# A change to a kernel

A Trainium2 kernel in Tile for eight cores. Each change is traced through the code before it is run; then its result is given, and at the end why.

## The inputs

From the reference program:

~~~python
kernel_name = 'mk_xattn_ffn_d2_seqx_r8_aa58ba'
~~~

The reference program's inputs, by name, type and shape, before any split over the cores:

~~~text
x: bfloat16 [16, 128, 256]
ctx_2048: bfloat16 [16, 128, 256]
mask_Bx1x2048_fk1: bfloat16 [16, 1, 256]
L0_xattn_ssm_kernel: bfloat16 [16, 256]
L0_xattn_D: bfloat16 [16]
L0_ffn_wa: bfloat16 [256, 16]
L0_ffn_rg: bfloat16 [16, 256, 128]
L0_ffn_rgb: bfloat16 [16, 128]
L0_ffn_rw1: bfloat16 [16, 256, 128]
L0_ffn_rb1: bfloat16 [16, 128]
L0_ffn_rw2: bfloat16 [16, 128, 256]
L0_ffn_rb2: bfloat16 [16, 256]
L0_ffn_sg: bfloat16 [2, 256, 128]
L0_ffn_sgb: bfloat16 [2, 128]
L0_ffn_sw1: bfloat16 [2, 256, 128]
L0_ffn_sb1: bfloat16 [2, 128]
L0_ffn_sw2: bfloat16 [2, 128, 256]
L0_ffn_sb2: bfloat16 [2, 256]
L1_xattn_Wq: bfloat16 [128, 128]
L1_xattn_bq: bfloat16 [128]
L1_xattn_Wk: bfloat16 [128, 128]
L1_xattn_bk: bfloat16 [128]
L1_xattn_Wv: bfloat16 [128, 128]
L1_xattn_bv: bfloat16 [128]
L1_ffn_W_fc: bfloat16 [1024, 256]
L1_ffn_W_proj: bfloat16 [256, 1024]
~~~

## The kernel

This version passes the check below. Parts that the changes do not touch are left out, as marked.

~~~python
import concourse.bass as bass
from concourse import mybir
BF = mybir.dt.bfloat16
F32 = mybir.dt.float32
FH = mybir.dt.float16
TSC = 1.0 / 32.0
EUL = 2.718281828459045
ALU = mybir.AluOpType
ACTF = mybir.ActivationFunctionType
AX = mybir.AxisListType
ALLG = [list(range(8))]
NEG = 1.0e6
BIG = 1.0e18
SCL = 8.0 ** -0.5
def input_shard_spec():
    B = ("core_a", "core_b", "hbm")
    return {
        "x": (B, None, None),
        "ctx_2048": (B, None, None),
        "mask_Bx1x2048_fk1": (B, None, None),
        "L1_ffn_W_fc": (B, None),
        "L1_ffn_W_proj": (None, B),
    }
def _ap(ap, dims, off=0):
    return bass.AP(ap.tensor, ap.offset + off, [list(ap.ap[0])] + [list(d) for d in dims])
class Bank:
    def __init__(self):
        self.users, self.tile, self.left = [], None, 0
    def f32(self, *shape):
        return self._v(self.tile, shape)
    def as_(self, dt, *shape):
        return self._v(self.tile.bitcast(dt), shape)
    def _v(self, ap, shape):
        n = 1
        for d in shape:
            n *= d
        ap = ap[:, 0:n]
        if len(shape) == 1:
            return ap
        names = [f"a{i}" for i in range(len(shape))]
        return ap.rearrange("p (" + " ".join(names) + ") -> p " + " ".join(names), **{n_: d for n_, d in zip(names, shape)})
class Op:
    __slots__ = ("eng", "dur", "fn", "deps", "succ", "alloc", "banks", "prio", "ready", "need", "idx", "lat", "bias", "start", "cls", "name", "mode")
class Plan:
    CROSS, SAME = 100.0, 127.0
    CAPS = {"x0": 3, "x1": 2, "S": 3, "E": 2, "F": 2}
    def __init__(self):
        self.ops, self.keys, self.bias = [], {}, 0.0
    def add(self, eng, dur, fn, r=(), w=(), a=(), alloc=(), after=(), lat=0.0, cls=None, mode="f"):
        o = Op()
        o.cls, o.mode, o.name = cls, mode, [k for k in tuple(w) + tuple(a) if isinstance(k, str)]
        o.eng, o.dur, o.fn, o.alloc, o.idx, o.lat, o.bias = eng, float(dur), fn, tuple(alloc), len(self.ops), lat, self.bias
        deps = set(after)
        for k in r:
            st = self.keys.setdefault(k, [[], [], []])
            deps.update(st[1])
            st[2].append(o)
        for k in a:
            st = self.keys.setdefault(k, [[], [], []])
            deps.update(st[0])
            deps.update(st[2])
            st[1].append(o)
        for k in w:
            st = self.keys.setdefault(k, [[], [], []])
            deps.update(st[1])
            deps.update(st[2])
            self.keys[k] = [[o], [o], []]
        deps.discard(o)
        o.deps, o.succ, o.need, o.ready = list(deps), [], len(deps), 0.0
        for d in deps:
            d.succ.append(o)
        o.banks = tuple(k for k in tuple(r) + tuple(w) + tuple(a) if isinstance(k, Bank))
        for b in set(o.banks):
            b.users.append(o)
            b.left += 1
        self.ops.append(o)
        return o
    def order(self, nbanks):
        for o in reversed(self.ops):
            o.prio = o.dur + o.lat + max([s_.prio + (self.SAME if s_.eng == o.eng else self.CROSS) for s_ in o.succ], default=0.0)
        for o in self.ops:
            o.prio = 1.0e6 - o.idx if o.eng == "D" else o.prio + o.bias
        free = [(0.0, i) for i in range(nbanks)]
        clock, pend = {}, {}
        for o in self.ops:
            clock.setdefault(o.eng, 0.0)
            pend.setdefault(o.eng, [])
            if o.need == 0:
                pend[o.eng].append(o)
        def pick(n):
            return sorted(free)[:n]
        res, flight, xfer = [], [], 0.0
        bar = next(o for o in self.ops if "scr" in o.name)
        waiting = {bar}
        pmode = "f"
        held = {c: 0 for c in self.CAPS}
        self.occ = [[] for _ in range(nbanks)]
        left = len(self.ops)
        while left:
            best = None
            for e, lst in pend.items():
                if not lst:
                    continue
                cand = []
                for o in lst:
                    if e == "D" and o.idx > bar.idx and bar in waiting:
                        continue
                    t = max(clock[e], o.ready)
                    if o.alloc:
                        if len(free) < len(o.alloc) or (o.cls and held[o.cls] >= self.CAPS[o.cls]):
                            continue
                        got = pick(len(o.alloc))
                        if got is None:
                            continue
                        t = max([t] + [x[0] for x in got])
                    cand.append((t, o))
                if not cand:
                    continue
                t, o = min(cand, key=lambda c: (c[0], -c[1].prio, c[1].idx))
                while True:
                    near = [c for c in cand if c[1].prio > o.prio and c[0] <= t + 60.0 + (0.6 * o.dur if c[1].prio > o.prio + 2000.0 else 0.0)]
                    if not near:
                        break
                    t, o = max(near, key=lambda c: (c[1].prio, -c[1].idx))
                if best is None or t < best[0]:
                    best = (t, o)
            assert best is not None, "no operation can run"
            t, o = best
            pend[o.eng].remove(o)
            if o.alloc:
                got = pick(len(o.alloc))
                for b, x in zip(o.alloc, got):
                    free.remove(x)
                    b.tile = x[1]
                    b.t0, b.cls = t, o.cls
                    if o.cls:
                        held[o.cls] += 1
            if o.eng == "T":
                if o.mode != pmode:
                    o.dur += 109.0
                pmode = o.mode
            end = t + o.dur
# ... lines 143 to 167 left out
        res.sort(key=lambda o: (o.start, o.idx))
        return res
def kernel(tc, ins, outs):
    nc = tc.nc
    V, S, G, T = nc.vector, nc.scalar, nc.gpsimd, nc.tensor
# ... lines 173 to 175 left out
    with ExitStack() as es:
        cp = es.enter_context(tc.tile_pool(name="cp", bufs=1))
        ps = es.enter_context(tc.tile_pool(name="ps", bufs=1, space=bass.MemoryType.PSUM))
        dr = es.enter_context(tc.tile_pool(name="dr", bufs=1, space=bass.MemoryType.DRAM))
        P = Plan()
        NB = 6
        def ct(shape, dt, name):
            return cp.tile(shape, dt, name=name)
        def dve(dur, fn, **k):
            return P.add("V", dur, fn, **k)
        def act(dur, fn, **k):
            return P.add("S", dur, fn, **k)
        def pool(dur, fn, **k):
            return P.add("G", dur, fn, **k)
        def pe(dur, fn, **k):
            return P.add("T", dur, fn, **k)
        def dma(nbytes, dst, src, w, r=()):
            return P.add("D", max(nbytes / 330.0, 70.0), lambda: nc.sync.dma_start(out=dst, in_=src), w=w, r=r, lat=2000.0)
        def dmas(dst, src, w, nb=8192):
            return dma(nb, dst, src, w)
        xs = ct([128, 2, 256], BF, "xs")
# ... lines 197 to 199 left out
        scr = dr.tile([16, 384], BF, name="scr")
        cscr = dr.tile([16, 128], BF, name="cscr")
# ... lines 202 to 217 left out
        wmap = {}
        def load_chunk(kind, st, n):
            nm = f"{kind}{st}"
            g_t = ct([128, n, 2, 128], BF, "wg" + nm)
            u_t = ct([128, n, 2, 128], BF, "wu" + nm)
            d_t = ct([128, n, 256], BF, "wd" + nm)
            for t_, key in ((g_t, "g"), (u_t, "w1")):
                src = ins[f"L0_ffn_{kind}{key}"][st:st + n]
                dma(65536 * n, t_[:].rearrange("p e k f -> p e (k f)"), src.rearrange("e (p k) f -> p e (k f)", k=2), [key + nm])
            dma(65536 * n, d_t[:], ins[f"L0_ffn_{kind}w2"][st:st + n].rearrange("e f d -> f e d"), ["w2" + nm])
            for j in range(n):
                e = st + j + (2 if kind == "r" else 0)
                wmap[e] = (g_t, u_t, d_t, j, nm)
# ... lines 231 to 241 left out
        WA = ct([128, 2, 16], BF, "WA")
# ... lines 243 to 261 left out
        for i in range(8, 16, 4):
            load_chunk("r", i, 4)
        ident = ct([128, 128], BF, "ident")
        identh = ct([128, 128], FH, "identh")
        id32 = ct([128, 128], FH, "id32")
        ones = ct([128, 512], BF, "ones")
        nhalf = ct([128, 1], F32, "nhalf")
        eul = ct([128, 16], F32, "eul")
        sel = ct([128, 16, 128], BF, "sel")
        acc = ps.tile([128, 2, 256], F32, name="acc")
        avt = ps.tile([128, 2, 256], F32, name="avt")
        banks = [ps.tile([128, 512], F32, name=f"bank{i}")[:, :] for i in range(NB)]
        P.bias = 60000.0
        pool(130, lambda: G.memset(ident[:], 0.0), w=["ident"])
        pool(300, lambda: G.affine_select(out=ident[:], in_=ident[:], compare_op=ALU.not_equal, fill=1.0, base=0,
                                          pattern=[[-1, 128]], channel_multiplier=1), w=["ident"])
        dve(102, lambda: V.tensor_copy(identh[:], ident[:]), r=["ident"], w=["identh"])
        dve(102, lambda: V.tensor_scalar(id32[:], ident[:], 1.0 / TSC, None, ALU.mult), r=["ident"], w=["id32"])
        dve(300, lambda: V.memset(ones[:], 1.0), w=["ones"])
        dve(20, lambda: V.memset(nhalf[:], -0.5), w=["nhalf"])
        P.bias = 0.0
        dve(20, lambda: V.memset(eul[:], EUL), w=["eul"])
        e0 = ct([128, 128], BF, "e0")
        dve(50, lambda: V.memset(e0[:], 0.0), w=["e0"])
# ... lines 286 to 294 left out
        gtab = [act(1283, lambda: S.preload_act_table_set("gelu_and_others"), w=["table"])]
        def layernorm(src, skey, dst, dkey, psum=True, on_act=False):
            st = ct([128, 6], F32, "st" + dkey)
            mv = ct([128, 2], F32, "mv" + dkey)
            rs = ct([128, 2], F32, "rs" + dkey)
            dve(333, lambda: V.bn_stats(st[:], src), r=[skey], w=["st" + dkey])
            dve(75, lambda: V.bn_aggr(mv[:], st[:]), r=["st" + dkey], w=["mv" + dkey])
            dve(69, lambda: V.tensor_scalar(rs[:, 0:1], mv[:, 1:2], 1e-5, None, ALU.add), r=["mv" + dkey], w=["rs" + dkey])
            pool(505, lambda: G.tensor_tensor(rs[:, 1:2], rs[:, 0:1], nhalf[:], ALU.pow), r=["nhalf"], w=["rs" + dkey])
            if on_act:
                nb = ct([128, 1], F32, "nb" + dkey)
                dve(69, lambda: V.scalar_tensor_tensor(nb[:], mv[:, 0:1], -1.0, rs[:, 1:2], ALU.mult, ALU.mult),
                    r=["rs" + dkey, "mv" + dkey], w=["nb" + dkey])
                return act(490, lambda: S.activation(dst, src, ACTF.Identity, bias=nb[:], scale=rs[:, 1:2]),
                           r=[skey, "rs" + dkey, "nb" + dkey], w=[dkey])
            return dve(452 if psum else 256, lambda: V.tensor_scalar(dst, src, mv[:, 0:1], rs[:, 1:2], ALU.subtract, ALU.mult),
                       r=[skey, "rs" + dkey, "mv" + dkey], w=[dkey])
# ... lines 312 to 316 left out
        dve(202, lambda: V.tensor_copy(cr[:], _ap(cs[:], [[256, 2], [128, 2], [-1, 128]], 127)), r=["cs"], w=["cr"])
        def to_l(src, skeys, dst, dkey, lb, second):
            bk = Bank()
            def f():
                for b in range(2):
                    T.transpose(bk.as_(FH, 2, 128)[:, b, :], src[:, b, lb * 128:(lb + 1) * 128], identh[:])
# ... lines 323 to 333 left out
                def f(mb=mb, b=b):
                    base = ce[:, mb, b, :, :]
                    in0 = _ap(base, [[16, 16], [0, 8], [1, 8]])
                    in1 = _ap(base, [[16, 16], [1, 8], [1, 8]])
                    V.tensor_tensor(kv[:, mb, :, b, :].rearrange("p h (d i) -> p h d i", d=8), in0, in1, ALU.mult)
                dve(602, f, r=[f"ce{mb}a", f"ce{mb}b"], w=[f"kv{mb}{b}"])
        P.bias = 4000.0
# ... lines 341 to 344 left out
        P.bias = 0.0
# ... lines 346 to 351 left out
                def f(hq=hq, lb=lb, bk=bk):
                    yp = bk.f32(4, 2, 64)
                    for hh in range(4):
                        h = hq * 4 + hh
                        o = yp[:, hh, :, :]
                        if lb == 0:
                            T.matmul(o, lhsT=Tt[:, h, 0:128], rhs=kv[:, 0, h, :, :], start=True, stop=True)
                        else:
                            T.matmul(o, lhsT=Tt[:, h, 128:256], rhs=kv[:, 0, h, :, :], start=True, stop=False)
                            T.matmul(o, lhsT=Tt[:, h, 0:128], rhs=kv[:, 1, h, :, :], start=False, stop=True)
# ... lines 362 to 370 left out
        for b in range(2):
            for lb in range(2):
                for hf in range(2):
                    def f(b=b, lb=lb, hf=hf):
                        in0 = ys[:, lb, 8 * hf:8 * hf + 8, b, :].rearrange("p h (d j) -> p d h j", d=8)
                        in1 = _ap(qe[:, lb, b, 8 * hf:8 * hf + 8, :], [[1, 8], [16, 8], [1, 8]])
                        V.tensor_tensor(P1[:, b, lb, :, 8 * hf:8 * hf + 8, :], in0, in1, ALU.mult)
                    dve(335, f, r=[f"ys{lb}{2 * hf}", f"ys{lb}{2 * hf + 1}", f"qe{lb}a", f"qe{lb}b"], w=[f"P1{b}{lb}{hf}"])
                def f(b=b, lb=lb):
                    for d in range(8):
                        T.matmul(acc[:, b, lb * 128:(lb + 1) * 128], lhsT=P1[:, b, lb, d, :, :].rearrange("p h j -> p (h j)"),
                                 rhs=id32[:], start=False, stop=(lb == 1 and d == 7), skip_group_check=True)
# ... lines 383 to 386 left out
        def f(bkb=bkb):
            for q in range(9):
                T.transpose(bkb.as_(BF, 9, 4)[:, q, :], rows[:, q, :], ident[0:4, 0:4])
        pe(300, f, r=["rowsg0", "rowsg1", "rowsb10", "rowsb11", "ident"], w=[bkb], alloc=[bkb])
        dve(110, lambda bkb=bkb: V.tensor_copy(bc[:], bkb.as_(BF, 9, 4)), r=[bkb], w=["bc"])
        bk = Bank()
        pe(60, lambda bk=bk: T.transpose(bk.as_(BF, 4), mblk[:], ident[0:4, 0:4]), r=["mblk", "ident"], w=[bk], alloc=[bk])
        dve(80, lambda bk=bk: V.tensor_copy(colb[:], bk.as_(BF, 4)), r=[bk], w=["colb"])
        ind = ct([128, 2, 128], BF, "ind")
        pool(241, lambda: G.memset(ind[:], 0.0), w=["ind"])
        pool(300, lambda: G.affine_select(out=ind[:], in_=ind[:], compare_op=ALU.not_equal, fill=1.0, base=0,
                                          pattern=[[-1, 2], [0, 128]], channel_multiplier=1), w=["ind"])
        xn = ct([128, 2, 256], FH, "xn")
# ... lines 400 to 402 left out
        cb = ct([128, 2, 16, 128], BF, "cb")
        pr = ct([128, 2, 2, 16], F32, "pr")
        m8 = ct([128, 2, 8], F32, "m8")
        rp = ct([128, 2, 16], F32, "rp")
        cmb = ct([128, 2, 18], BF, "cmb")
        dve(20, lambda: V.memset(cmb[:, :, 0:2], 1.0), w=["cmbo"])
        dsum = ct([128, 2, 2], F32, "dsum")
        def moe_in(b):
            k_ = lambda n: f"{n}{b}"
            layernorm(acc[:, b, :], f"acc{b}", xn[:, b, :], k_("xn"))
            bk, bl, bm = Bank(), Bank(), Bank()
            def f():
                for k in range(2):
                    T.transpose(bk.as_(FH, 2, 128)[:, k, :], xn[:, b, :].rearrange("p (d k) -> p k d", k=2)[:, k, :], identh[:])
            pe(220, f, r=[k_("xn"), "identh"], w=[bk], alloc=[bk])
            act(264, lambda: S.copy(xnT[:, b, :, :], bk.as_(FH, 2, 128)), r=[bk], w=[k_("xnT")])
            def f():
                for k in range(2):
                    T.matmul(bl.f32(16), lhsT=xnT[:, b, k, :], rhs=WA[:, k, :], start=(k == 0), stop=(k == 1))
            pe(60, f, r=[k_("xnT"), "WA"], w=[bl], alloc=[bl])
            dve(81, lambda: V.tensor_scalar(pr[:, b, 1, :], bl.f32(16), -1.0, None, ALU.mult), r=[bl], w=[k_("pr1")])
            pool(2893, lambda: G.tensor_tensor(pr[:, b, 1, :], eul[:], pr[:, b, 1, :], ALU.pow), r=["eul"], w=[k_("pr1")])
            dve(77, lambda: V.tensor_scalar(pr[:, b, 1, :], pr[:, b, 1, :], 1.0, None, ALU.add), w=[k_("pr1")])
            dve(169, lambda: V.reciprocal(pr[:, b, 0, :], pr[:, b, 1, :]), r=[k_("pr1")], w=[k_("pr0")])
            dve(85, lambda: V.max(m8[:, b, :], pr[:, b, 0, :]), r=[k_("pr0")], w=[k_("m8")])
            dve(69, lambda: V.tensor_tensor(dsum[:, b, 0:1], m8[:, b, 0:1], m8[:, b, 1:2], ALU.add), r=[k_("m8")], w=[k_("ds")])
            dve(20, lambda: V.memset(m8[:, b, 2:8], -1.0), w=[k_("m8")])
            dve(85, lambda: V.match_replace(out=rp[:, b, :], in_to_replace=m8[:, b, :], in_values=pr[:, b, 0, :], imm_value=0.0),
                r=[k_("m8"), k_("pr0")], w=[k_("rp")])
            dve(85, lambda: V.tensor_tensor(pr[:, b, 0, :], pr[:, b, 0, :], rp[:, b, :], ALU.subtract), r=[k_("rp")], w=[k_("pr0")])
            dve(75, lambda: V.reciprocal(dsum[:, b, 1:2], dsum[:, b, 0:1]), w=[k_("ds")])
            dve(80, lambda: V.tensor_scalar(cmb[:, b, 2:18], pr[:, b, 0, :], dsum[:, b, 1:2], None, ALU.mult),
                r=[k_("pr0"), k_("ds"), "cmbo"], w=[k_("cmb")])
            pe(70, lambda: T.transpose(bm.as_(BF, 128)[0:18, :], cmb[:, b, :], ident[:]), r=[k_("cmb"), "ident"], w=[bm], alloc=[bm])
            dve(131, lambda: V.tensor_copy(cT[0:18, b, :], bm.as_(BF, 128)[0:18, :]), r=[bm], w=[k_("cT")])
            P.bias -= 14000.0
            if b:
                c_ = cscr[:]
                dma(4096, c_, cT[2:18, 1, :], ["cscr"], ["cT1"])
                dma(524288, cb[:, 1, :, :], bass.AP(c_.tensor, c_.offset, [[0, 128], [128, 16], [1, 128]]), [f"cb1{q}" for q in range(4)], ["cscr"])
            for q in range(0 if b else 4):
                bq = Bank()
                def f(q=q, bq=bq):
                    for j in range(4):
                        T.matmul(bq.f32(4, 128)[:, j, :], lhsT=sel[:, q * 4 + j, :], rhs=cT[:, b, :], start=True, stop=True)
                pe(300, f, r=[k_("cT"), "sel"], w=[bq], alloc=[bq])
                if q == 3 and b == 0:
                    dve(600, lambda q=q, bq=bq: V.tensor_copy(cb[:, b, q * 4:q * 4 + 4, :], bq.f32(4, 128)), r=[bq], w=[f"cb{b}{q}"])
                else:
                    act(478, lambda q=q, bq=bq: S.copy(cb[:, b, q * 4:q * 4 + 4, :], bq.f32(4, 128)), r=[bq], w=[f"cb{b}{q}"])
            pe(131, lambda: T.matmul(acc[:, b, :], lhsT=identh[:], rhs=xn[:, b, :], start=False, stop=False, skip_group_check=True),
               r=[k_("xn"), "identh"], a=[f"acc{b}"])
            pe(131, lambda: T.matmul(acc[:, b, :], lhsT=cT[:, b, :], rhs=b2r[:], start=False, stop=False, skip_group_check=True),
               r=[k_("cT"), "b2r0", "b2r1"], a=[f"acc{b}"])
        gelus = []
        def expert_pair(b, q):
# ... lines 459 to 464 left out
            def f():
                if b:
                    T.matmul(bk.f32(2, 256)[:, 1, :], lhsT=urow[:, q, :], rhs=ind[:].rearrange("k i t -> k (i t)"), start=True, stop=False,
                             skip_group_check=True)
                for gu, t_ in ((1, u_t), (0, g_t)):
                    for i in range(2):
                        for k in range(2):
                            T.matmul(bk.f32(2, 2, 128)[:, gu, i, :], lhsT=t_[:, j + i, k, :], rhs=xnT[:, b, k, :],
                                     start=(k == 0 and not (b and gu)), stop=(k == 1), skip_group_check=(b == 1))
# ... lines 474 to 476 left out
            for i in range(2):
                gelus.append(act(251, lambda i=i: S.activation(ge[:, i, :], bk.f32(2, 2, 128)[:, 0, i, :], ACTF.Gelu, bias=bc[:, q, i:i + 1]),
                                 r=[bk, "bc"], w=[f"ge{nmk}{i}"], after=gtab))
                if b == 0:
                    dve(263, lambda i=i: V.scalar_tensor_tensor(y0[:, i, :], bk.f32(2, 2, 128)[:, 1, i, :], bc[:, q, 2 + i:3 + i], ge[:, i, :],
                                                                ALU.add, ALU.mult),
                        r=[bk, "bc", f"ge{nmk}{i}"], w=[f"{yk}{nmk}{i}"])
            if b:
                dve(335, lambda: V.tensor_tensor(y0[:], bk.f32(2, 2, 128)[:, 1, :, :], ge[:], ALU.mult),
                    r=[bk, f"ge{nmk}0", f"ge{nmk}1"], w=[f"{yk}{nmk}0", f"{yk}{nmk}1"])
            if q:
                gate = lambda eng: eng.tensor_tensor(yc[:], y0[:], cb[:, b, e0 - 2:e0, :], ALU.mult)
                kw = dict(r=[f"y0{nmk}0", f"y0{nmk}1", f"cb{b}{(e0 - 2) // 4}"], w=[f"yc{nmk}0", f"yc{nmk}1"])
                if b or q % 2:
                    pool(625, lambda: gate(G), **kw)
                else:
                    dve(202, lambda: gate(V), **kw)
            for i in range(2):
                pe(131, lambda i=i: T.matmul(acc[:, b, :], lhsT=yc[:, i, :], rhs=d_t[:, j + i, :], start=False, stop=False,
                                             skip_group_check=True),
                   r=[f"yc{nmk}{i}", "w2" + nm], a=[f"acc{b}"])
        WvT = ct([128, 128], BF, "WvT")
        WqA = ct([128, 2, 4, 2, 16], BF, "WqA")
        WkA = ct([128, 2, 4, 2, 16], BF, "WkA")
# ... lines 501 to 505 left out
        Ks = ct([128, 2, 2, 256], BF, "Ks")
        Kv = ct([128, 2, 4, 2, 256], BF, "Kv")
        Vp = ct([128, 4, 4, 4, 32], BF, "Vp")
        Op = ct([128, 4, 32], BF, "Op")
        rr = lambda t_, p: t_[:, p, :, :, :].rearrange("c g v j -> c (g v j)")
        def attn_prep():
            for i, t_ in enumerate((WqA, WkA, bqA, bkA)):
                pool(240, lambda t_=t_: G.memset(t_[:], 0.0), w=[("WqA", "WkA", "bqA", "bkA")[i]])
            for i in range(4):
                pool(455, lambda i=i: G.memset(Vp[:, i, :, :, :], 0.0), w=[f"Vp{i}"])
            bk = Bank()
            def f():
                for i in range(3):
                    T.transpose(bk.as_(BF, 3, 128)[:, i, :], wqkv[:, i, :], ident[:])
            pe(320, f, r=["wqkv0", "wqkv1", "wqkv2", "ident"], w=[bk], alloc=[bk])
            act(160, lambda: S.copy(WvT[:], bk.as_(BF, 3, 128)[:, 2, :]), r=[bk], w=["WvT"])
            for p in range(2):
                for (dst, i, nm) in ((WqA, 0, "WqA"), (WkA, 1, "WkA")):
                    act(110, lambda p=p, dst=dst, i=i: S.copy(
                        dst[:, p, :, :, 0:8],
                        bk.as_(BF, 3, 128)[:, i, :].rearrange("c (g p v j) -> c g p v j", g=4, p=2, v=2)[:, :, p, :, :]),
                        r=[bk], w=[nm])
                for (dst, i, nm) in ((bqA, 0, "bqA"), (bkA, 1, "bkA")):
                    pool(176, lambda p=p, dst=dst, i=i: G.tensor_copy(
                        dst[0:1, p, :, :, 0:8],
                        brow[0:1, i, :].rearrange("c (g p v j) -> c g p v j", g=4, p=2, v=2)[:, :, p, :, :]),
                        r=[f"brow{i}"], w=[nm])
            pool(70, lambda: G.memset(bqA[0:1].rearrange("c p g v j -> c (p g v) j")[:, :, 9:10], 1.0), w=["bqA"])
            pool(70, lambda: G.memset(bkA[0:1].rearrange("c p g v j -> c (p g v) j")[:, :, 8:9], 1.0), w=["bkA"])
            pool(70, lambda: G.memset(bkA[0:2].rearrange("c p g v j -> c (p g v) j")[:, :, 9:10], NEG), w=["bkA"])
            pool(70, lambda: G.memset(bkA[0:1].rearrange("c p g v j -> c (p g v) j")[:, :, 9:10], -NEG), w=["bkA"])
            pool(881, lambda: G.memset(dini[:], 0.0), w=["dini"])
            pool(741, lambda: G.tensor_scalar(dini[0:1, :, 1, :], mrow[:], -BIG, BIG, ALU.mult, ALU.add), r=["mrow"], w=["dini"])
            pool(455, lambda: G.memset(vrow[:], 0.0), w=["vrow"])
            for w_ in range(4):
                pool(70, lambda w_=w_: G.memset(vrow[:, w_, :, w_, :], 1.0), w=["vrow"])
            bv = Bank()
            def f():
                for v in range(4):
                    T.matmul(bv.f32(4)[:, v:v + 1], lhsT=rr(vrow, v), rhs=ones[0:1, 0:1], start=True, stop=True)
# ... lines 546 to 549 left out
                def f(p=p, bK=bK):
                    kps = bK.f32(512)
                    T.matmul(kps, lhsT=rr(WkA, p), rhs=cs[:].rearrange("c b s -> c (b s)"), start=True, stop=False)
                    T.matmul(kps, lhsT=rr(bkA, p), rhs=om[:].rearrange("o b s -> o (b s)"), start=False, stop=True)
# ... lines 554 to 566 left out
            def f():
                vps = bV.f32(4, 128)
                T.matmul(vps, lhsT=e0[:], rhs=brow[:, 2, :].unsqueeze(1).to_broadcast([128, 4, 128]), start=True,
                         stop=False, skip_group_check=True)
                for i in range(4):
                    T.matmul(vps[:, i, :], lhsT=cs[:, i // 2, (i % 2) * 128:(i % 2) * 128 + 128], rhs=WvT[:], start=False,
                             stop=(i == 3), skip_group_check=True)
# ... lines 574 to 588 left out
        def ternary():
# ... lines 590 to 603 left out
            def f():
                for i in range(4):
                    T.transpose(bk.as_(BF, 4, 128)[:, i, :], tn[:, 2 * i:2 * i + 2, :].rearrange("p a b -> p (a b)"), ident[:])
            pe(430, f, r=["tn", "ident"], w=[bk], alloc=[bk])
            act(478, lambda: S.copy(wsend[:], bk.as_(BF, 512)), r=[bk], w=["wsend"])
        def share(after):
            def f():
                with tc.collective(replica_groups=ALLG, shared_outs=[wall[:]], sems=1) as cc:
                    (rv,) = cc.sems
                    cc.remote_dma_broadcast_einops(wall[:], wsend[:], remote_sem=rv, repeat="R p f -> S p R f")
                    cc.wait_inc(rv, 16, acquire=[wall[:]])
            return pool(5000, f, r=["wsend"], w=["wall"], after=after)
        t3 = ct([128, 2, 256], FH, "t3")
        Qs = ct([128, 2, 2, 256], BF, "Qs")
        Qf = ct([128, 2, 2, 2, 256], BF, "Qf")
        NM = ct([128, 2, 2, 2, 2, 4, 2, 16], BF, "NM")
        fin = ct([128, 2, 256], BF, "fin")
        ev = ct([128, 2, 8, 256], BF, "ev")
        x3 = ct([128, 2, 256], F32, "x3")
        at = ct([128, 2, 256], BF, "at")
        x4n = ct([128, 2, 256], FH, "x4n")
        for b in range(2):
            for p in range(2):
                pool(455, lambda b=b, p=p: G.memset(NM[:, b, p, :, :, :, :, :], 0.0), w=[f"NMz{b}{p}"])
        def attn_q(b):
            layernorm(acc[:, b, :], f"acc{b}", t3[:, b, :], f"t3{b}", on_act=True)
            bk = Bank()
            def f():
                for p in range(2):
                    T.matmul(bk.f32(2, 256)[:, p, :], lhsT=rr(WqA, p), rhs=t3[:, b, :], start=True, stop=False)
                    T.matmul(bk.f32(2, 256)[:, p, :], lhsT=rr(bqA, p), rhs=ones[:, 0:256], start=False, stop=True)
            pe(524, f, r=["WqA", "bqA", f"t3{b}", "ones"], w=[bk], alloc=[bk])
            act(478, lambda: S.copy(Qs[:, b, :, :], bk.f32(2, 256)), r=[bk], w=[f"Qs{b}"])
        def attn_max(b, p, v):
            nmk = []
            for w_ in (v, v + 2):
                bks = [Bank(), Bank()]
                def f(w_=w_, bks=bks):
                    for tb in range(2):
                        for hf in range(2):
                            sl = slice(64 * hf, 64 * hf + 64)
                            T.matmul(bks[hf].f32(2, 256)[:, tb, :], lhsT=Qs[sl, b, p, tb * 128:tb * 128 + 128], rhs=Kv[sl, p, w_, b, :],
                                     start=True, stop=True)
                pe(262, f, r=[f"Qs{b}", f"Kv{p}{w_}"], w=bks, alloc=bks, cls="S", mode="r")
# ... lines 648 to 658 left out
            def f():
                q2 = bk.f32(256)
                T.matmul(q2, lhsT=ident[:], rhs=Qs[:, b, p, :], start=True, stop=False, skip_group_check=True)
                for tb in range(2):
                    T.matmul(q2[:, tb * 128:tb * 128 + 128], lhsT=NM[:, b, p, v, tb, :, :, :].rearrange("t g v j -> t (g v j)"), rhs=ident[:],
                             start=False, stop=(tb == 1), skip_group_check=True)
            pe(263, f, r=nmk + ["ident", f"NMz{b}{p}", f"Qs{b}"], w=[bk], alloc=[bk])
            act(264, lambda: S.copy(Qf[:, b, p, v, :], bk.f32(256)), r=[bk], w=[f"Qf{b}{p}{v}"])
            P.bias -= 4000.0
        def attn_start(b):
            pe(263, lambda: T.matmul(avt[:].rearrange("p n t -> p (n t)"), lhsT=e0[:],
                                     rhs=dini[:, b, :, :].rearrange("o n t -> o (n t)"), start=True, stop=False, skip_group_check=True),
               r=["e0", "dini"], w=["av"])
        def attn_exp(b, p, v, after):
            if b == 0 and p == 0:
                pes = Tt[:, 8 * v:8 * v + 8, :].rearrange("p (g s) t -> p g s t", g=4)
            elif b == 0:
                pes = P1[:, v, :, :, :, :].rearrange("p l d h j -> p (l d h j)").bitcast(BF).rearrange("p (g s t) -> p g s t", g=4, s=2)
            elif p == 0:
                pes = kv[:, v, :, :, :].rearrange("p h b i -> p (h b i)").bitcast(BF).rearrange("p (g s t) -> p g s t", g=4, s=2)
            else:
                pes = ys[:, v, :, :, :].rearrange("p h b i -> p (h b i)").bitcast(BF).rearrange("p (g s t) -> p g s t", g=4, s=2)
            for g in (0, 2, 1, 3):
                bk = Bank()
                w_ = 2 * (g % 2) + v
                def f(w_=w_, g=g, bk=bk):
                    sl = slice(64 * (g // 2), 64 * (g // 2) + 64)
                    for sb in range(2):
                        T.matmul(bk.f32(2, 256)[:, sb, :], lhsT=Kv[sl, p, w_, b, sb * 128:sb * 128 + 128], rhs=Qf[sl, b, p, v, :],
                                 start=True, stop=True)
                pe(262, f, r=[f"Qf{b}{p}{v}", f"Kv{p}{w_}"], w=[bk], alloc=[bk], after=after, cls="E", mode="r")
                act(500, lambda g=g, bk=bk, pes=pes: S.activation(pes[:, g, :, :], bk.f32(2, 256), ACTF.Exp, scale=SCL),
                    r=[bk], w=[f"pe{b}{p}{v}{g}"], after=after)
            r_ = 2 * p + v
            last = (p == 1 and v == 1)
            def f(v=v, pes=pes, r_=r_, last=last):
                for sb in range(2):
                    for n in range(2):
                        for g in range(4):
                            lhsT = Vp[:, 2 * b + sb, g, r_, :] if n == 0 else Op[:, r_, :]
                            T.matmul(avt[32 * g:32 * g + 32, n, :], lhsT=lhsT, rhs=pes[:, g, sb, :],
                                     start=False, stop=last and sb == 1, skip_group_check=True)
            pe(524, f, r=[f"pe{b}{p}{v}{g}" for g in range(4)] + [f"Vp{2 * b}", f"Vp{2 * b + 1}", "Op"], a=["av"], mode="c")
        def attn_out(b):
            ld = ct([128, 256], F32, f"ld{b}")
            le = ct([128, 256], F32, f"le{b}")
            act(264, lambda: S.activation(ld[:], avt[:, 1, :], ACTF.Ln), r=["av"], w=[f"ld{b}"])
            act(264, lambda: S.activation(le[:], ld[:], ACTF.Exp, scale=-1.0), r=[f"ld{b}"], w=[f"le{b}"])
            dve(335, lambda: V.tensor_tensor(at[:, b, :], avt[:, 0, :], le[:], ALU.mult), r=["av", f"le{b}"], w=[f"at{b}"])
            pe(131, lambda: T.matmul(acc[:, b, :], lhsT=ident[:], rhs=at[:, b, :], start=False, stop=True, skip_group_check=True),
               r=[f"at{b}", "ident"], a=[f"acc{b}"])
        def ffn(b):
            st = ct([128, 6], F32, f"stf{b}")
            mv = ct([128, 2], F32, f"mvf{b}")
            ls = ct([128, 2], F32, f"lsf{b}")
            dve(333, lambda: V.bn_stats(st[:], acc[:, b, :]), r=[f"acc{b}"], w=[f"stf{b}"])
            dve(75, lambda: V.bn_aggr(mv[:], st[:]), r=[f"stf{b}"], w=[f"mvf{b}"])
            act(65, lambda: S.activation(ls[:, 0:1], mv[:, 1:2], ACTF.Ln, bias=epsl[:, 0:1]), r=[f"mvf{b}", "epsl"], w=[f"lsf{b}0"], after=[etab])
            act(65, lambda: S.activation(ls[:, 1:2], ls[:, 0:1], ACTF.Exp, scale=-0.5), r=[f"lsf{b}0"], w=[f"lsf{b}1"])
            dve(452, lambda: V.tensor_scalar(x4n[:, b, :], acc[:, b, :], mv[:, 0:1], ls[:, 1:2], ALU.subtract, ALU.mult),
                r=[f"acc{b}", f"mvf{b}", f"lsf{b}1"], w=[f"x4n{b}"])
            act(264, lambda: S.copy(x3[:, b, :], acc[:, b, :]), r=[f"acc{b}"], w=[f"x3{b}"])
            bk = Bank()
            def f():
                for k in range(2):
                    T.transpose(bk.as_(FH, 2, 128)[:, k, :], x4n[:, b, k * 128:(k + 1) * 128], identh[:])
            pe(140, f, r=[f"x4n{b}", "identh"], w=[bk], alloc=[bk])
            xT = ct([128, 2, 128], FH, f"xT{b}")
            act(264, lambda: S.copy(xT[:], bk.as_(FH, 2, 128)), r=[bk], w=[f"xT{b}"])
            rl = ct([128, 8, 128], BF, f"rl{b}")
            hh = ct([128, 8, 128], BF, f"hh{b}")
            hs = ct([128, 8, 128], BF, f"hs{b}")
            bs, bo = Bank(), Bank()
            for qt in range(4):
                bz = Bank()
                sl = slice(qt * 2, qt * 2 + 2)
                kk = f"{b}{qt}"
                def f(qt=qt, bz=bz):
                    for j in range(2):
                        hb = qt * 2 + j
                        for k in range(2):
                            T.matmul(bz.f32(2, 128)[:, j, :], lhsT=wall[:, hb, k * 128:(k + 1) * 128], rhs=xT[:, k, :],
                                     start=(k == 0), stop=(k == 1))
                pe(264, f, r=["wall", f"xT{b}"], w=[bz], alloc=[bz], cls="F")
                act(264, lambda sl=sl, bz=bz: S.activation(rl[:, sl, :], bz.f32(2, 128), ACTF.Relu), r=[bz], w=["rl" + kk])
                sq1 = lambda eng, sl=sl: eng.tensor_tensor(hh[:, sl, :], rl[:, sl, :], rl[:, sl, :], ALU.mult)
                if b == 0:
                    pool(625, lambda sq1=sq1: sq1(G), r=["rl" + kk], w=["hh" + kk])
                else:
                    dve(200, lambda sq1=sq1: sq1(V), r=["rl" + kk], w=["hh" + kk])
                sq = lambda eng, sl=sl: eng.tensor_tensor(hs[:, sl, :], hh[:, sl, :], hh[:, sl, :], ALU.mult)
                if b == 0:
                    pool(625, lambda sq=sq: sq(G), r=["hh" + kk], w=["hs" + kk])
                else:
                    dve(200, lambda sq=sq: sq(V), r=["hh" + kk], w=["hs" + kk])
            def f():
                for hb in range(8):
                    T.matmul(bs.f32(1), lhsT=hs[:, hb, :], rhs=ones[:, 0:1], start=(hb == 0), stop=(hb == 7))
            pe(250, f, r=[f"hs{b}{i}" for i in range(4)] + ["ones"], w=[bs], alloc=[bs])
            for i in range(2):
                def f(i=i):
                    for hb in range(4 * i, 4 * i + 4):
                        T.matmul(bo.f32(256), lhsT=hh[:, hb, :], rhs=wall[:, hb, 256:512], start=(hb == 0), stop=(hb == 7))
                pe(524, f, r=[f"hh{b}{2 * i}", f"hh{b}{2 * i + 1}", "wall"], w=[bo], alloc=[bo] if i == 0 else [])
            rs = ct([128, 2], F32, f"rsf{b}")
            act(65, lambda: S.activation(rs[:, 0:1], bs.f32(1), ACTF.Ln, bias=epsl[:, 1:2], scale=1.0 / 1024.0), r=[bs, "epsl"], w=[f"rsf{b}"])
            act(65, lambda: S.activation(rs[:, 1:2], rs[:, 0:1], ACTF.Exp, scale=-0.5), w=[f"rsf{b}"])
            dve(396, lambda: V.scalar_tensor_tensor(fin[:, b, :], bo.f32(256), rs[:, 1:2], x3[:, b, :], ALU.mult, ALU.add),
                r=[bo, f"rsf{b}", f"x3{b}"], w=[f"fin{b}"])
            def f():
                with tc.collective(replica_groups=ALLG, shared_outs=[ev[:, b, :, :]], sems=1) as cc:
                    (rv,) = cc.sems
                    cc.remote_dma_broadcast_einops(ev[:, b, :, :], fin[:, b, :], remote_sem=rv, repeat="R p f -> S p R f")
                    cc.wait_inc(rv, 16, acquire=[ev[:, b, :, :]])
            pool(3500, f, r=[f"fin{b}"], w=[f"ev{b}"])
            dma(524288, out.rearrange("(r b) s l -> b s r l", b=2)[b], ev[:, b, :, :], ["out"], [f"ev{b}"])
        P.bias = 30000.0
        moe_in(0)
        P.bias = 20000.0
# ... lines 778 to 782 left out
        P.bias = 10000.0
        attn_prep()
        P.bias = -25000.0
        ternary()
        P.bias = 20000.0
# ... lines 788 to 818 left out
        at_ = 500.0
        def target(t0, t1):
            for i, oc in enumerate(P.occ):
                if all(t1 < x0 or t0 > x1 for x0, x1 in oc):
                    return banks[i], 512, True
            for x0, x1, ap in wins:
                if t0 > x0 and t1 < x1:
                    return ap, 256, False
            return None, 0, False
# ... lines 828 to 849 left out
~~~

## The check

Each version is built for the chip and then run in the instruction-level simulator with its race detector on. The run must end, and the outputs must be finite and agree with the reference within bounds. A version can fail by a data race, a semaphore race, a deadlock, NaN or inf, wrong values, a read of memory that it has not written, or a refusal by the build. The simulator fills memory that was never written with NaN and refuses most reads of bytes that still belong to an earlier tile. Tile gives a tile its slot at its first write; tiles of one tag take their slots in the order in which the code first writes them, while other ready work may be reordered; a deadlock over slots is found when the kernel is built.

## Change 1, to the kernel above

~~~diff
--- before.py
+++ after.py
@@ -43,9 +43,9 @@
     __slots__ = ("eng", "dur", "fn", "deps", "succ", "alloc", "banks", "prio", "ready", "need", "idx", "lat", "bias", "start", "cls", "name", "mode")
 class Plan:
     CROSS, SAME = 100.0, 127.0
-    CAPS = {"x0": 3, "x1": 2, "S": 3, "E": 2, "F": 2}
+    CAPS = {"x0": 3, "x1": 3, "S": 3, "E": 2, "F": 2}
     def __init__(self):
-        self.ops, self.keys, self.bias = [], {}, 0.0
+        self.ops, self.keys, self.bias, self.tag = [], {}, 0.0, {}
     def add(self, eng, dur, fn, r=(), w=(), a=(), alloc=(), after=(), lat=0.0, cls=None, mode="f"):
         o = Op()
         o.cls, o.mode, o.name = cls, mode, [k for k in tuple(w) + tuple(a) if isinstance(k, str)]
@@ -69,7 +69,7 @@
         o.deps, o.succ, o.need, o.ready = list(deps), [], len(deps), 0.0
         for d in deps:
             d.succ.append(o)
-        o.banks = tuple(k for k in tuple(r) + tuple(w) + tuple(a) if isinstance(k, Bank))
+        o.banks = tuple(self.tag.get(k, k) for k in tuple(r) + tuple(w) + tuple(a) if isinstance(self.tag.get(k, k), Bank))
         for b in set(o.banks):
             b.users.append(o)
             b.left += 1
@@ -94,7 +94,7 @@
         waiting = {bar}
         pmode = "f"
         held = {c: 0 for c in self.CAPS}
-        self.occ = [[] for _ in range(nbanks)]
+        self.occ = [[] for _ in range(nbanks + 1)]
         left = len(self.ops)
         while left:
             best = None
@@ -107,7 +107,7 @@
                         continue
                     t = max(clock[e], o.ready)
                     if o.alloc:
-                        if len(free) < len(o.alloc) or (o.cls and held[o.cls] >= self.CAPS[o.cls]):
+                        if len(free) < len(o.alloc) or (o.cls and held[o.cls] + len(o.alloc) > self.CAPS[o.cls]):
                             continue
                         got = pick(len(o.alloc))
                         if got is None:
@@ -116,12 +116,13 @@
                     cand.append((t, o))
                 if not cand:
                     continue
-                t, o = min(cand, key=lambda c: (c[0], -c[1].prio, c[1].idx))
+                pr = (lambda x: x.prio + (0.0 if x.mode == pmode else 0.0)) if e == "T" else (lambda x: x.prio)
+                t, o = min(cand, key=lambda c: (c[0], -pr(c[1]), c[1].idx))
                 while True:
-                    near = [c for c in cand if c[1].prio > o.prio and c[0] <= t + 60.0 + (0.6 * o.dur if c[1].prio > o.prio + 2000.0 else 0.0)]
+                    near = [c for c in cand if pr(c[1]) > pr(o) and c[0] <= t + 60.0 + (0.6 * o.dur if pr(c[1]) > pr(o) + 2000.0 else 0.0)]
                     if not near:
                         break
-                    t, o = max(near, key=lambda c: (c[1].prio, -c[1].idx))
+                    t, o = max(near, key=lambda c: (pr(c[1]), -c[1].idx))
                 if best is None or t < best[0]:
                     best = (t, o)
             assert best is not None, "no operation can run"
@@ -271,6 +272,10 @@
         acc = ps.tile([128, 2, 256], F32, name="acc")
         avt = ps.tile([128, 2, 256], F32, name="avt")
         banks = [ps.tile([128, 512], F32, name=f"bank{i}")[:, :] for i in range(NB)]
+        banks.append(acc[:].rearrange("p b l -> p (b l)"))
+        accb = Bank()
+        accb.tile, accb.t0, accb.cls = NB, 0.0, None
+        P.tag = {"acc0": accb, "acc1": accb}
         P.bias = 60000.0
         pool(130, lambda: G.memset(ident[:], 0.0), w=["ident"])
         pool(300, lambda: G.affine_select(out=ident[:], in_=ident[:], compare_op=ALU.not_equal, fill=1.0, base=0,
@@ -406,7 +411,7 @@
         rp = ct([128, 2, 16], F32, "rp")
         cmb = ct([128, 2, 18], BF, "cmb")
         dve(20, lambda: V.memset(cmb[:, :, 0:2], 1.0), w=["cmbo"])
-        dsum = ct([128, 2, 2], F32, "dsum")
+        dsum = ct([128, 2, 4], F32, "dsum")
         def moe_in(b):
             k_ = lambda n: f"{n}{b}"
             layernorm(acc[:, b, :], f"acc{b}", xn[:, b, :], k_("xn"))
@@ -420,19 +425,24 @@
                 for k in range(2):
                     T.matmul(bl.f32(16), lhsT=xnT[:, b, k, :], rhs=WA[:, k, :], start=(k == 0), stop=(k == 1))
             pe(60, f, r=[k_("xnT"), "WA"], w=[bl], alloc=[bl])
-            dve(81, lambda: V.tensor_scalar(pr[:, b, 1, :], bl.f32(16), -1.0, None, ALU.mult), r=[bl], w=[k_("pr1")])
-            pool(2893, lambda: G.tensor_tensor(pr[:, b, 1, :], eul[:], pr[:, b, 1, :], ALU.pow), r=["eul"], w=[k_("pr1")])
-            dve(77, lambda: V.tensor_scalar(pr[:, b, 1, :], pr[:, b, 1, :], 1.0, None, ALU.add), w=[k_("pr1")])
-            dve(169, lambda: V.reciprocal(pr[:, b, 0, :], pr[:, b, 1, :]), r=[k_("pr1")], w=[k_("pr0")])
-            dve(85, lambda: V.max(m8[:, b, :], pr[:, b, 0, :]), r=[k_("pr0")], w=[k_("m8")])
-            dve(69, lambda: V.tensor_tensor(dsum[:, b, 0:1], m8[:, b, 0:1], m8[:, b, 1:2], ALU.add), r=[k_("m8")], w=[k_("ds")])
-            dve(20, lambda: V.memset(m8[:, b, 2:8], -1.0), w=[k_("m8")])
-            dve(85, lambda: V.match_replace(out=rp[:, b, :], in_to_replace=m8[:, b, :], in_values=pr[:, b, 0, :], imm_value=0.0),
-                r=[k_("m8"), k_("pr0")], w=[k_("rp")])
-            dve(85, lambda: V.tensor_tensor(pr[:, b, 0, :], pr[:, b, 0, :], rp[:, b, :], ALU.subtract), r=[k_("rp")], w=[k_("pr0")])
+            lg, sg = pr[:, b, 1, :], rp[:, b, 0:2]
+            dve(81, lambda: V.tensor_copy(lg, bl.f32(16)), r=[bl], w=[k_("lg")])
+            dve(85, lambda: V.max(m8[:, b, :], lg), r=[k_("lg")], w=[k_("m8")])
+            dve(69, lambda: V.tensor_scalar(sg, m8[:, b, 0:2], -1.0, 85.0, ALU.mult, ALU.min), r=[k_("m8")], w=[k_("sg")])
+            pool(664, lambda: G.tensor_tensor(sg, eul[:, 0:2], sg, ALU.pow), r=["eul"], w=[k_("sg")])
+            dve(20, lambda: V.memset(m8[:, b, 2:8], -3.0e38), w=[k_("m8")])
+            dve(85, lambda: V.match_replace(out=pr[:, b, 0, :], in_to_replace=m8[:, b, :], in_values=lg, imm_value=-3.2e38),
+                r=[k_("m8"), k_("lg")], w=[k_("mk")])
+            dve(85, lambda: V.tensor_tensor(pr[:, b, 0, :], pr[:, b, 0, :], lg, ALU.not_equal), r=[k_("lg")], w=[k_("mk")])
+            dve(69, lambda: V.scalar_tensor_tensor(dsum[:, b, 0:1], sg[:, 0:1], 2.0, sg[:, 1:2], ALU.add, ALU.add), r=[k_("sg")], w=[k_("ds")])
             dve(75, lambda: V.reciprocal(dsum[:, b, 1:2], dsum[:, b, 0:1]), w=[k_("ds")])
-            dve(80, lambda: V.tensor_scalar(cmb[:, b, 2:18], pr[:, b, 0, :], dsum[:, b, 1:2], None, ALU.mult),
-                r=[k_("pr0"), k_("ds"), "cmbo"], w=[k_("cmb")])
+            dve(69, lambda: V.tensor_scalar(dsum[:, b, 3:4], sg[:, 1:2], sg[:, 0:1], dsum[:, b, 1:2], ALU.subtract, ALU.mult),
+                r=[k_("sg"), k_("ds")], w=[k_("dw")])
+            dve(69, lambda: V.tensor_scalar(dsum[:, b, 2:3], sg[:, 0:1], 1.0, dsum[:, b, 1:2], ALU.add, ALU.mult),
+                r=[k_("sg"), k_("ds")], w=[k_("w2_")])
+            dve(80, lambda: V.tensor_scalar(lg, lg, m8[:, b, 0:1], dsum[:, b, 3:4], ALU.is_equal, ALU.mult), r=[k_("m8"), k_("dw"), k_("mk")], w=[k_("lg")])
+            dve(85, lambda: V.scalar_tensor_tensor(cmb[:, b, 2:18], lg, dsum[:, b, 2:3], pr[:, b, 0, :], ALU.add, ALU.mult),
+                r=[k_("lg"), k_("w2_"), k_("mk"), "cmbo"], w=[k_("cmb")])
             pe(70, lambda: T.transpose(bm.as_(BF, 128)[0:18, :], cmb[:, b, :], ident[:]), r=[k_("cmb"), "ident"], w=[bm], alloc=[bm])
             dve(131, lambda: V.tensor_copy(cT[0:18, b, :], bm.as_(BF, 128)[0:18, :]), r=[bm], w=[k_("cT")])
             P.bias -= 14000.0
@@ -491,6 +501,7 @@
                     pool(625, lambda: gate(G), **kw)
                 else:
                     dve(202, lambda: gate(V), **kw)
+            P.bias += 0.0 * b
             for i in range(2):
                 pe(131, lambda i=i: T.matmul(acc[:, b, :], lhsT=yc[:, i, :], rhs=d_t[:, j + i, :], start=False, stop=False,
                                              skip_group_check=True),
@@ -526,7 +537,7 @@
                         bk.as_(BF, 3, 128)[:, i, :].rearrange("c (g p v j) -> c g p v j", g=4, p=2, v=2)[:, :, p, :, :]),
                         r=[bk], w=[nm])
                 for (dst, i, nm) in ((bqA, 0, "bqA"), (bkA, 1, "bkA")):
-                    pool(176, lambda p=p, dst=dst, i=i: G.tensor_copy(
+                    dve(80, lambda p=p, dst=dst, i=i: V.tensor_copy(
                         dst[0:1, p, :, :, 0:8],
                         brow[0:1, i, :].rearrange("c (g p v j) -> c g p v j", g=4, p=2, v=2)[:, :, p, :, :]),
                         r=[f"brow{i}"], w=[nm])
@@ -620,13 +631,14 @@
         fin = ct([128, 2, 256], BF, "fin")
         ev = ct([128, 2, 8, 256], BF, "ev")
         x3 = ct([128, 2, 256], F32, "x3")
-        at = ct([128, 2, 256], BF, "at")
+        x2 = ct([128, 2, 256], F32, "x2")
         x4n = ct([128, 2, 256], FH, "x4n")
         for b in range(2):
             for p in range(2):
                 pool(455, lambda b=b, p=p: G.memset(NM[:, b, p, :, :, :, :, :], 0.0), w=[f"NMz{b}{p}"])
         def attn_q(b):
             layernorm(acc[:, b, :], f"acc{b}", t3[:, b, :], f"t3{b}", on_act=True)
+            act(264, lambda: S.copy(x2[:, b, :], acc[:, b, :]), r=[f"acc{b}"], w=[f"x2{b}"])
             bk = Bank()
             def f():
                 for p in range(2):
@@ -678,17 +690,20 @@
                 pes = kv[:, v, :, :, :].rearrange("p h b i -> p (h b i)").bitcast(BF).rearrange("p (g s t) -> p g s t", g=4, s=2)
             else:
                 pes = ys[:, v, :, :, :].rearrange("p h b i -> p (h b i)").bitcast(BF).rearrange("p (g s t) -> p g s t", g=4, s=2)
-            for g in (0, 2, 1, 3):
-                bk = Bank()
-                w_ = 2 * (g % 2) + v
-                def f(w_=w_, g=g, bk=bk):
-                    sl = slice(64 * (g // 2), 64 * (g // 2) + 64)
+            for w2 in range(2):
+                bks = [Bank(), Bank()]
+                w_ = 2 * w2 + v
+                def f(w_=w_, bks=bks):
                     for sb in range(2):
-                        T.matmul(bk.f32(2, 256)[:, sb, :], lhsT=Kv[sl, p, w_, b, sb * 128:sb * 128 + 128], rhs=Qf[sl, b, p, v, :],
-                                 start=True, stop=True)
-                pe(262, f, r=[f"Qf{b}{p}{v}", f"Kv{p}{w_}"], w=[bk], alloc=[bk], after=after, cls="E", mode="r")
-                act(500, lambda g=g, bk=bk, pes=pes: S.activation(pes[:, g, :, :], bk.f32(2, 256), ACTF.Exp, scale=SCL),
-                    r=[bk], w=[f"pe{b}{p}{v}{g}"], after=after)
+                        for hf in range(2):
+                            sl = slice(64 * hf, 64 * hf + 64)
+                            T.matmul(bks[hf].f32(2, 256)[:, sb, :], lhsT=Kv[sl, p, w_, b, sb * 128:sb * 128 + 128], rhs=Qf[sl, b, p, v, :],
+                                     start=True, stop=True)
+                pe(262, f, r=[f"Qf{b}{p}{v}", f"Kv{p}{w_}"], w=bks, alloc=bks, after=after, cls="E", mode="r")
+                for hf in range(2):
+                    g = 2 * hf + w2
+                    act(500, lambda g=g, bk=bks[hf], pes=pes: S.activation(pes[:, g, :, :], bk.f32(2, 256), ACTF.Exp, scale=SCL),
+                        r=[bks[hf]], w=[f"pe{b}{p}{v}{g}"], after=after)
             r_ = 2 * p + v
             last = (p == 1 and v == 1)
             def f(v=v, pes=pes, r_=r_, last=last):
@@ -704,20 +719,18 @@
             le = ct([128, 256], F32, f"le{b}")
             act(264, lambda: S.activation(ld[:], avt[:, 1, :], ACTF.Ln), r=["av"], w=[f"ld{b}"])
             act(264, lambda: S.activation(le[:], ld[:], ACTF.Exp, scale=-1.0), r=[f"ld{b}"], w=[f"le{b}"])
-            dve(335, lambda: V.tensor_tensor(at[:, b, :], avt[:, 0, :], le[:], ALU.mult), r=["av", f"le{b}"], w=[f"at{b}"])
-            pe(131, lambda: T.matmul(acc[:, b, :], lhsT=ident[:], rhs=at[:, b, :], start=False, stop=True, skip_group_check=True),
-               r=[f"at{b}", "ident"], a=[f"acc{b}"])
+            dve(335, lambda: V.tensor_tensor(le[:], avt[:, 0, :], le[:], ALU.mult), r=["av"], w=[f"le{b}"])
+            dve(330, lambda: V.tensor_tensor(x3[:, b, :], le[:], x2[:, b, :], ALU.add), r=[f"le{b}", f"x2{b}"], w=[f"x3{b}"])
         def ffn(b):
             st = ct([128, 6], F32, f"stf{b}")
             mv = ct([128, 2], F32, f"mvf{b}")
             ls = ct([128, 2], F32, f"lsf{b}")
-            dve(333, lambda: V.bn_stats(st[:], acc[:, b, :]), r=[f"acc{b}"], w=[f"stf{b}"])
+            dve(333, lambda: V.bn_stats(st[:], x3[:, b, :]), r=[f"x3{b}"], w=[f"stf{b}"])
             dve(75, lambda: V.bn_aggr(mv[:], st[:]), r=[f"stf{b}"], w=[f"mvf{b}"])
             act(65, lambda: S.activation(ls[:, 0:1], mv[:, 1:2], ACTF.Ln, bias=epsl[:, 0:1]), r=[f"mvf{b}", "epsl"], w=[f"lsf{b}0"], after=[etab])
             act(65, lambda: S.activation(ls[:, 1:2], ls[:, 0:1], ACTF.Exp, scale=-0.5), r=[f"lsf{b}0"], w=[f"lsf{b}1"])
-            dve(452, lambda: V.tensor_scalar(x4n[:, b, :], acc[:, b, :], mv[:, 0:1], ls[:, 1:2], ALU.subtract, ALU.mult),
-                r=[f"acc{b}", f"mvf{b}", f"lsf{b}1"], w=[f"x4n{b}"])
-            act(264, lambda: S.copy(x3[:, b, :], acc[:, b, :]), r=[f"acc{b}"], w=[f"x3{b}"])
+            dve(256, lambda: V.tensor_scalar(x4n[:, b, :], x3[:, b, :], mv[:, 0:1], ls[:, 1:2], ALU.subtract, ALU.mult),
+                r=[f"x3{b}", f"mvf{b}", f"lsf{b}1"], w=[f"x4n{b}"])
             bk = Bank()
             def f():
                 for k in range(2):
@@ -740,17 +753,21 @@
                             T.matmul(bz.f32(2, 128)[:, j, :], lhsT=wall[:, hb, k * 128:(k + 1) * 128], rhs=xT[:, k, :],
                                      start=(k == 0), stop=(k == 1))
                 pe(264, f, r=["wall", f"xT{b}"], w=[bz], alloc=[bz], cls="F")
-                act(264, lambda sl=sl, bz=bz: S.activation(rl[:, sl, :], bz.f32(2, 128), ACTF.Relu), r=[bz], w=["rl" + kk])
                 sq1 = lambda eng, sl=sl: eng.tensor_tensor(hh[:, sl, :], rl[:, sl, :], rl[:, sl, :], ALU.mult)
-                if b == 0:
-                    pool(625, lambda sq1=sq1: sq1(G), r=["rl" + kk], w=["hh" + kk])
+                sq = lambda eng, sl=sl: eng.tensor_tensor(hs[:, sl, :], hh[:, sl, :], hh[:, sl, :], ALU.mult)
+                if b and qt % 2:
+                    dve(396, lambda sl=sl, bz=bz: V.scalar_tensor_tensor(hh[:, sl, :], bz.f32(2, 128), 0.0, bz.f32(2, 128), ALU.max, ALU.mult),
+                        r=[bz], w=["hh" + kk])
                 else:
-                    dve(200, lambda sq1=sq1: sq1(V), r=["rl" + kk], w=["hh" + kk])
-                sq = lambda eng, sl=sl: eng.tensor_tensor(hs[:, sl, :], hh[:, sl, :], hh[:, sl, :], ALU.mult)
+                    act(264, lambda sl=sl, bz=bz: S.activation(rl[:, sl, :], bz.f32(2, 128), ACTF.Relu), r=[bz], w=["rl" + kk])
+                    if b == 0:
+                        pool(625, lambda sq1=sq1: sq1(G), r=["rl" + kk], w=["hh" + kk])
+                    else:
+                        dve(200, lambda sq1=sq1: sq1(V), r=["rl" + kk], w=["hh" + kk])
                 if b == 0:
                     pool(625, lambda sq=sq: sq(G), r=["hh" + kk], w=["hs" + kk])
                 else:
-                    dve(200, lambda sq=sq: sq(V), r=["hh" + kk], w=["hs" + kk])
+                    act(264, lambda sl=sl: S.activation(hs[:, sl, :], hh[:, sl, :], ACTF.Square), r=["hh" + kk], w=["hs" + kk])
             def f():
                 for hb in range(8):
                     T.matmul(bs.f32(1), lhsT=hs[:, hb, :], rhs=ones[:, 0:1], start=(hb == 0), stop=(hb == 7))
~~~

### Trace

1. The diff, hunk by hunk:
   - `CAPS["x1"]` goes 2 to 3, and `Plan` gains `tag`.
   - `o.banks` maps string keys through `tag`.
   - `occ` gains a seventh list.
   - The class cap now counts `len(o.alloc)`.
   - `pr` wraps priority, adding 0.0.
   - `acc` becomes `banks[6]`, held by `accb`.
   - `dsum` widens to 4 columns, and the router is rewritten over `pr`, `rp`, `m8`, `dsum` and `cmb`.
   - `P.bias += 0.0 * b` is added.
   - The `bqA`/`bkA` copies move from GpSimd to VectorE.
   - `at` is replaced by `x2` (fp32), copied from `acc` in `attn_q`.
   - `attn_exp` issues two row tiles into two banks.
   - `attn_out` builds `x3` in SBUF, and `ffn` reads `x3`.
   - For `b == 1` and odd `qt`, `hh` comes from one VectorE instruction on `bz`. For `b == 1`, `hs` becomes a ScalarE Square.

2. Caps. "E" is 2 and each exp op now allocates 2 banks, so `held + 2 > 2` is false only at held 0: one pair at a time. "S" is 3 with pairs of 2, so again one pair. With held 0 both classes can proceed, so the new inequality alone never blocks for ever. The release code is left out (order, partly left out) and is not guessed at.

3. `acc` as a pool bank. Can it be handed out while still needed? `accb.tile = NB` is index 6, `occ` has 7 entries and `banks` has 7, so the indices match. Every printed op with key `acc0` or `acc1` adds to `accb.left`. Printed users are the expert matmuls, both layernorms and the new `x2` copy. `attn_out` and `ffn` no longer name `acc`: the identity matmul is gone, and `bn_stats`, `x4n` and the sum read `x3`. So no printed reader comes after the last tagged one. `accb.t0 = 0.0` is what `target` needs to keep filler matmuls out before release, if the unseen lines record `occ` from `t0`. PSUM total: 1 + 1 + 6 banks of 2 KiB is 16 KiB, with no new tile.

4. Router arithmetic. Let e1, e2 be exp(-m1), exp(-m2).
   - `sg` holds min(-m, 85) and then its power of e, at most about 8e36, which is finite.
   - `dsum0 = e1 + 2 + e2` and `dsum1 = 1/dsum0`.
   - `dsum3 = (e2 - e1)/(2+e1+e2)` and `dsum2 = (1+e1)/(2+e1+e2)`.
   - The second-best sigmoid share is (1+e1)/(2+e1+e2), which is `dsum2`. The best share is that plus `dsum3`, which is (1+e2)/(2+e1+e2). Both equal the old normalised sigmoids.
   - The mask: `match_replace` puts -3.2e38 over the two best, and `not_equal` gives 1 there and 0 elsewhere. -3.2e38 lies inside fp32.

5. Router order. `max` writes `m8`; `sg` reads columns 0:2; the memset of columns 2:8 has `w=m8` and so follows that reader. `match_replace` reads `m8` and `lg`. The `is_equal` step overwrites `lg` and reads `mk`, so it follows both mask ops. `dw` and `w2_` read `ds` after the reciprocal. Columns 2 and 3 of `dsum` are written before their uses as pointer scalars. All are fp32, so two pointer scalars share one dtype. `rp` columns 0:2 are written before the GpSimd power reads them. No unwritten byte is read.

6. Bias rows on VectorE. `dst[0:1]` and `brow[0:1]` both start at partition 0, and keys `bqA`/`bkA` keep the memsets ordered. Tile generates the cross-engine waits.

7. `attn_exp`. For `sb` 0 and 1, `hf` 0 writes `bks[0]` from partitions 0:64 and `hf` 1 writes `bks[1]` from 64:128. Do different row tiles meet in one bank? No: `bks[hf]` separates them, as the PSUM collision rule requires. For `w2` 0, `g` is 0 and 2; for 1, `g` is 1 and 3. `w_ = 2*w2 + v` equals the old `2*(g % 2) + v`. All four `pe` keys are written.

8. `attn_out`. `le` is rewritten from `avt` (PSUM) and `le` (SBUF), one PSUM tensor. `x3 = le + x2` has both inputs in SBUF at partition 0. `x2` is written in `attn_q` under `x2{b}` first. Growth is 1 KiB per partition for `x2` against `at`; the whole SBUF total cannot be formed from the printed lines.

9. `ffn`, `b == 0`: `rl`, then GpSimd squares, all in SBUF, unchanged. For `b == 1`, `qt` 0 and 2: Relu into `rl`, VectorE product from SBUF, Square on ScalarE. `hs` reads `hh` under the right key.

10. `ffn`, `b == 1`, `qt` 1 and 3: `V.scalar_tensor_tensor(hh[:, sl, :], bz.f32(2, 128), 0.0, bz.f32(2, 128), ALU.max, ALU.mult)`. Is each operand legal? `bz` is a `Bank`, whose tile is one of `banks`, a PSUM view (`acc` included). Both tensor inputs are therefore PSUM. The Trainium skill's PSUM page states that a VectorE instruction takes at most one tensor input from PSUM, and that with two the second is read as zeros without an error. Its exceptions are pointer scalars and the match-value-load pairs. The third operand here is a full [128, 2, 128] tensor, and the instruction is not such a pair.

11. Consequence on the chip: hh = max(z, 0) * 0 = 0 for hidden blocks 2, 3, 6 and 7 of `b == 1`. Then `hs` is 0 there, the sum in `bs` loses half its terms, and `bo` loses four of eight products. `fin[:, 1]` would be finite and wrong. No other printed instruction puts two PSUM tensors into VectorE: `fin` pairs `bo` with SBUF `x3`, and the gate pairs `bk` with SBUF `ge`.

12. Weighing. Scheduling, routing and the two-bank exp close on printed lines. The one breach is certain on every schedule: two PSUM tensor inputs in step 10. An operand rule like this one is likely met when the kernel is built, ahead of any wrong number. If it is not enforced there, zeros would give wrong values; if the simulator reads both inputs plainly, the arithmetic relu(z)*z is right and it passes. The forecast is a refusal of that instruction, with real doubt about enforcement.

Verdict before the run: the build refuses it (chance of passing: 39 in 100).

### Result

The version was refused by the build.

~~~text
AssertionError: scalar_tensor_tensor: in0 and in1 cannot both be in PSUM; an instruction reads at most one non-scalar input from PSUM (copy one to SBUF first)
~~~

## Trying a fix

Step 10 found this: in0 and in1 of the refused scalar_tensor_tensor are both `bz.f32(2, 128)`. A repair that keeps a VectorE instruction with two tensor inputs must put one operand in SBUF. A VectorE max with 0.0 fills `rl`, then `sq1(V)` squares it, keeping odd `qt` off ScalarE.

~~~diff
--- before.py
+++ after.py
@@ -757,6 +757,6 @@
                 sq = lambda eng, sl=sl: eng.tensor_tensor(hs[:, sl, :], hh[:, sl, :], hh[:, sl, :], ALU.mult)
                 if b and qt % 2:
-                    dve(396, lambda sl=sl, bz=bz: V.scalar_tensor_tensor(hh[:, sl, :], bz.f32(2, 128), 0.0, bz.f32(2, 128), ALU.max, ALU.mult),
-                        r=[bz], w=["hh" + kk])
+                    dve(330, lambda sl=sl, bz=bz: V.tensor_scalar(rl[:, sl, :], bz.f32(2, 128), 0.0, None, ALU.max), r=[bz], w=["rl" + kk])
+                    dve(200, lambda sq1=sq1: sq1(V), r=["rl" + kk], w=["hh" + kk])
                 else:
                     act(264, lambda sl=sl, bz=bz: S.activation(rl[:, sl, :], bz.f32(2, 128), ACTF.Relu), r=[bz], w=["rl" + kk])
~~~

The new first instruction has one tensor input in PSUM and the square has none, so the refusal cannot recur there. `rl` exists already, no space is added, and its key orders the two operations. The bank is read once and then freed. The risk lies in what the build had not reached: the reuse of `acc` as a bank, whose release lines are left out, and races or values in the simulator. Chance of passing: 84 in 100.

The patched version passed the check.

The run confirms that the build accepts the patched version and that the simulator finds no fault; it was not run on a chip. The patch cures the fault, giving up the fused instruction. Once `rl` is filled as in the patch, `scalar_tensor_tensor` with `rl` as its second input in place of the square would also keep the limit. "keeping odd `qt` off ScalarE" is false: their `hs` Square stays there. "then freed" guesses at left-out release lines.

## Why change 1 failed

The rule is the one on the Trainium skill's PSUM page, and the build enforces it: a VectorE instruction takes at most one tensor input from PSUM, and giving the same view twice still makes two inputs. Before the change, ScalarE's Relu alone read `bz`, and the square took both of its inputs from `rl` in SBUF.

On a chip. The build refuses this version, so no program exists and nothing reaches a chip.

The trace in hindsight. The forecast was right. Step 10 decided it and holds. Step 3 is false where it says "Printed users are the expert matmuls, both layernorms and the new `x2` copy": `moe_in` also prints two matmuls with `a=[f"acc{b}"]`, one of `xn` and one of `cT` with `b2r`. Its finding that no printed reader follows still stands. Step 2's "so again one pair" is too strong for "S": at held 1 the sum 1 + 2 does not exceed 3, so the inequality admits a second pair while one bank of the first is still held, if the left-out release lines free the banks of a pair one by one; its count for "E" holds. Step 11 misnames one instruction: the printed `gate` multiplies `y0` by `cb`, and it is the `y0` instruction that pairs `bk` with `ge`; either way at most one tensor input is in PSUM. The result settles step 12's doubt whether the builder enforces the rule. Steps 2 and 3 rested partly on the left-out release code of `order`, so step 12's claim that scheduling closes "on printed lines" is too strong; the patched version's pass shows no fault there.

To carry over. For every VectorE instruction with two tensor inputs, such as one that fuses a PSUM evacuation with the next elementwise step, trace each tensor input to its memory; pointer scalars do not count: the same PSUM view given as both in0 and in1 already breaks the limit of one.
